# A change to a kernel

A Trainium2 kernel in raw Bass. Each change is traced through the code before it is run; then its result is given, and at the end why.

## The inputs

From the reference program:

~~~python
kernel_name = 'mk_conv_preact_d2_conv_nchw128_485cb5'
~~~

The reference program's inputs, by name, type and shape:

~~~text
x: float32 [16, 128, 128, 128]
L0_conv_w_in: float32 [256, 128]
L0_conv_b_in: float32 [256]
L0_conv_kg_w1: float32 [256, 256]
L0_conv_kg_b1: float32 [256]
L0_conv_kg_w2: float32 [2304, 256]
L0_conv_kg_b2: float32 [2304]
L0_conv_w_out: float32 [128, 256]
L0_conv_b_out: float32 [128]
L1_conv_freq_mask: float32 [1, 128, 1, 1]
L1_conv_amp_w: float32 [128, 128]
L1_conv_amp_b: float32 [128]
L1_conv_phase_w: float32 [128, 128]
L1_conv_phase_b: float32 [128]
~~~

## The kernel

This version passes the check below. Parts that the changes do not touch are left out, as marked.

~~~python
import concourse.bass as bass
from concourse import mybir
from contextlib import ExitStack
F32 = mybir.dt.float32
F16 = mybir.dt.float16
ALU = mybir.AluOpType
ACT = mybir.ActivationFunctionType
B, C, H, W = 16, 128, 128, 128
HID = 2 * C
TAPS = 9
ROWS = 8
SP = ROWS * W
TP = SP // 2
STRIPS = H // ROWS
N = B * STRIPS
PW = W + 2
RING = 32
XS_SLOTS = 24
LAG1 = 19
SIDE = 40
CW = W - SIDE
STATS = (B - 1) * STRIPS
GROUP = 4
EPS = 1e-5
def conv_preact_kernel(nc, x, w_in_t, b_in, w1_t, b1, w2_t, b2, w_out_t, b_out, mask, amp_w, amp_b,
                       ph_w, ph_b, cos_m, sin_m, group_m, ident_m, valid_m, out):
    ctx = ExitStack()
    with ctx:
        def sb(name, shape, dt=F32):
            return ctx.enter_context(nc.sbuf_tensor(name, shape, dt))
        def pb(name, shape):
            return ctx.enter_context(nc.psum_tensor(name, shape, F32))
        def sem(name):
            return ctx.enter_context(nc.semaphore(name))
        vectors = sb("vectors", [C, 320])
        taken = [0]
        def few(n):
            taken[0] += n
            return vectors[:, taken[0] - n:taken[0]]
        X = sb("X", [C, XS_SLOTS * SP])
        XS = sb("XS", [C, SP])
        hi = sb("hi", [C, RING + 2, PW], F16)
        lo = sb("lo", [C, RING + 2, PW], F16)
        xh = sb("xh", [C, RING + 2, PW])
        side = sb("side", [C, RING + 2, SIDE + 2])
        junk = sb("junk", [C, 3, SP], F16)
        wm = sb("wm", [C, 2, 2, SP])
        zt = sb("zt", [C, 2, TP])
        w2p = sb("w2p", [C, 2, 2, TAPS, HID], F16)
# ... lines 50 to 65 left out
        bk = few(TAPS)
# ... lines 67 to 73 left out
        beta = few(2)
        bp = [few(2), few(2)]
        kk = [few(2 * TAPS), few(2 * TAPS)]
        sumx, sqx = few(STRIPS), few(STRIPS)
        sum1, sq1 = few(4 * STRIPS), few(STRIPS)
        pooled = few(2)
        pm = few(4)
        hcx = few(2)
        kraw = few(4 * TAPS)
        st = {}
        for who in ("x", "1"):
            st[who] = {k: few(n) for k, n in
                       (("agg", 2), ("gm", 2), ("t", 1), ("v", 1), ("ln", 1), ("r0", 1), ("r", 1), ("mm", 2))}
# ... lines 87 to 93 left out
        accB = pb("accB", [C, SP])
        psBO = pb("psBO", [C, 2, TP])
        psB, psO = psBO[:, 0, :], psBO[:, 1, :]
# ... lines 97 to 103 left out
        s_zero = sem("s_zero")
        s_valid = sem("s_valid")
        s_hi = sem("s_hi")
        s_lo = sem("s_lo")
        s_xm = sem("s_xm")
        s_xe = sem("s_xe")
        s_cv = sem("s_cv")
        s_tap = sem("s_tap")
        s_st = sem("s_st")
        s_kb0 = sem("s_kb0")
        s_ks0 = sem("s_ks0")
        s_wa = sem("s_wa")
        s_wB = sem("s_wB")
# ... lines 117 to 123 left out
        s_sx = sem("s_sx")
        s_bx = sem("s_bx")
        s_b1 = sem("s_b1")
# ... lines 127 to 147 left out
        s_beta = sem("s_beta")
# ... lines 149 to 171 left out
        def strip(n):
            return X[:, n % XS_SLOTS * SP:(n % XS_SLOTS + 1) * SP]
        def half(n, t):
            return strip(n)[:, t * TP:(t + 1) * TP]
        def rows_of(ap):
            return ap.rearrange("p (r c) -> p r c", c=W)
        def conv_out(t):
            return psA[:, t, 0:4 * CW].rearrange("p (r c) -> p r c", c=CW)
        def conv_mish(n, t):
            return rows_of(wm[:, n % 2, 0, t * TP:(t + 1) * TP])[:, :, SIDE:W]
        def side_out():
            return accS[:, 0:ROWS * SIDE].rearrange("p (r c) -> p r c", c=SIDE)
        def stat_strips(n):
            if n < 5:
                return (2 * n, 2 * n + 1)
            return (n + 5,) if n + 5 < STATS else ()
        def small_bank(t):
            return psA[:, t, :]
        def early_bank(n, t):
            return ((psB, psO), (psL[:], psA[:, 1, :]))[n][t]
        def early_side(n):
            return (accS[:, 0:ROWS * (SIDE + 1)], accB[:, 0:ROWS * (SIDE + 1)])[n]
        def final_pair(s):
            return (accB[:], psA[:].rearrange("p t c -> p (t c)"), psBO[:].rearrange("p t c -> p (t c)"))[s % 3]
        def final_z(s):
            return wm[:, s // 2 % 2, s % 2, :]
        @block.sync
        def _(eng):
            def load_x(n):
                b, s = n // STRIPS, n % STRIPS
                if n >= XS_SLOTS:
                    m = n - XS_SLOTS
                    eng.wait_ge(s_out[m % 4], 16 * (m // 4 + 1))
                else:
                    eng.wait_ge(s_w2l, 2)
                eng.dma_start(strip(n), x[b, :, s * SP:(s + 1) * SP]).then_inc(s_xin[n % 4], 16)
            def load_stat(c):
                if c > 0:
                    eng.wait_ge(s_sx, c)
                    eng.wait_ge(s_bx, c)
                b, s = 1 + c // STRIPS, c % STRIPS
                eng.dma_start(XS[:], x[b, :, s * SP:(s + 1) * SP]).then_inc(s_sin, 16)
            def store(m):
                b, s = m // STRIPS, m % STRIPS
                eng.wait_ge(s_add, 2 * m + 2)
                eng.dma_start(out[b, :, s * SP:(s + 1) * SP], strip(m)).then_inc(s_out[m % 4], 16)
# ... lines 218 to 225 left out
            for n in range(N):
                if n >= LAG1 + 1:
                    store(n - LAG1 - 1)
                if STRIPS <= n + 4 < N:
                    load_x(n + 4)
                for c in stat_strips(n):
                    if c + 1 < STATS:
                        load_stat(c + 1)
# ... lines 234 to 244 left out
        def _(eng):
            act = nc.scalar.activation
            def moments(who, i):
# ... lines 248 to 250 left out
                eng.wait_ge(s_bx if who == "x" else s_b1, STRIPS * (i if who == "x" else i + 1))
                if i > (who == "x"):
                    eng.wait_ge(hk[who + "pool"], i)
                act(junk[:, 2, 0:sums.shape[1]], sums[:], ACT.Copy, scale=1.0 / (H * W), accum_out=agg[:, 0:1])
                act(junk[:, 2, 2 * STRIPS:3 * STRIPS], squares[:], ACT.Copy, scale=1.0 / (H * W),
                    accum_out=agg[:, 1:2]).then_inc(hk[who + "mom"], 1)
                eng.wait_ge(hk[who + "mom"], i + 1)
            def stats_group(who, i, ps):
                eng.wait_ge(hk[who + "gps"], i + 1)
                act(st[who]["gm"][:], ps[:, 0:2], ACT.Copy).then_inc(hk[who + "gsb"], 1)
# ... lines 261 to 266 left out
            def pooled_out(i, ps):
                eng.wait_ge(s_pps, i + 1)
                act(pm[:], ps[:, 0:4], ACT.Copy).then_inc(s_psb, 1)
# ... lines 270 to 275 left out
            def kernels_out(i, ps):
                eng.wait_ge(s_kps, i + 1)
                act(kraw[:], ps[:, 0:4 * TAPS], ACT.Copy).then_inc(s_ksb, 1)
            def bias_out(i, ps):
                eng.wait_ge(s_tps, i + 1)
                act(vb[:, i % 2, :], ps[0:64, 0:C], ACT.Copy).then_inc(s_vst, 1)
                act(junk[:, 2, 0:TAPS], bk[:], ACT.Copy, accum_out=beta[:, i % 2:i % 2 + 1]).then_inc(s_beta, 1)
                eng.wait_ge(s_beta, i + 1)
            def taps_high(i, u):
                eng.wait_ge(s_wt, 3 * i + u + 1)
                act(wa[:, i % 2, 0, 3 * u * C:3 * (u + 1) * C], wtmp[:], ACT.Copy).then_inc(s_wsh, 1)
# ... lines 287 to 289 left out
            def layer1_bias(i, ps):
                eng.wait_ge(s_lps, i + 1)
                act(lb[:, i % 2:i % 2 + 1], ps[:, 0:1], ACT.Identity, bias=cl[:, 0:1], scale=-1.0).then_inc(s_lb, 1)
            def edge_row(ring, n, src, bias=None):
                s, j, pw = n % STRIPS, n % 4, ring.shape[2]
                if s == 0:
                    act(ring[:, 0, :], zero.broadcast_to([C, pw]), ACT.Copy)
                elif s == STRIPS - 1:
                    act(ring[:, RING + 1, :], zero.broadcast_to([C, pw]), ACT.Copy)
                elif j == 0 or j == 3:
                    dst = ring[:, RING + 1 if j == 0 else 0, 1:(1 + W if pw == PW else pw)]
                    if bias is None:
                        act(dst, src, ACT.Copy)
                    else:
                        act(dst, src, ACT.Identity, bias=bias)
            def cast(n):
                if n < STRIPS:
                    eng.wait_ge(s_first[n], 16)
                else:
                    eng.wait_ge(s_xin[n % 4], 16 * (n // 4 - 3))
                if n >= 3:
                    eng.wait_ge(s_cv, 2 * (n - 3) + 1)
                if n >= 4:
                    eng.wait_ge(s_xm, 3 * (n - 4) + 3)
                xs, j = rows_of(strip(n)), n % 4
                edge_row(hi, n, xs[:, 0 if j == 0 else ROWS - 1, :])
                act(hi[:, 8 * j + 1:8 * j + 9, 1:1 + W], xs, ACT.Copy).then_inc(s_hi, 1)
            def evacuate(n, t, bank=None):
                eng.wait_ge(s_xm, 3 * n + t + 1)
                i, j = n // STRIPS, n % 4
                if t == 0:
                    if n >= 3:
                        eng.wait_ge(s_tap, 8 * (n - 2))
                    if n % STRIPS == 0:
                        eng.wait_ge(s_pl, i + 1)
                ps = rows_of(psB if bank is None else bank)
                b1 = bp[i % 2][:, 1:2]
                if (j == 0 and t == 0) or (j == 3 and t == 1):
                    edge_row(xh, n, ps[:, t * 3, :], bias=b1)
                r0 = 8 * j + 4 * t + 1
                act(xh[:, r0:r0 + 4, 1:1 + W], ps, ACT.Identity, bias=b1).then_inc(s_xe, 1)
            def evacuate_side(n, at=None):
                eng.wait_ge(s_xm, 3 * n + 3)
                if n >= 3:
                    eng.wait_ge(s_st, 8 * (n - 2))
                i, j = n // STRIPS, n % 4
                ps = (psB[:, 0:ROWS * (SIDE + 1)] if at is None else at).rearrange("p (r c) -> p r c", c=SIDE + 1)
                b0 = bp[i % 2][:, 0:1]
                edge_row(side, n, ps[:, 0 if j == 0 else ROWS - 1, :], bias=b0)
                act(side[:, 8 * j + 1:8 * j + 9, 1:2 + SIDE], ps, ACT.Identity, bias=b0).then_inc(s_xe, 1)
            def first_tap_b(n):
                i, j = n // STRIPS, n % 4
                eng.wait_ge(s_xe, min(3 * n + (6 if n == 0 else 5), 3 * N))
                eng.wait_ge(s_kk, i + 1)
                if n >= 1:
                    eng.wait_ge(s_wB, n)
                act(rows_of(accB[:]), xh[:, 8 * j:8 * j + 8, 0:W], ACT.Copy,
                    scale=kk[i % 2][:, TAPS:TAPS + 1]).then_inc(s_kb0, 1)
            def first_tap_side(n):
                i, j = n // STRIPS, n % 4
                eng.wait_ge(s_xe, min(3 * n + 6, 3 * N))
                eng.wait_ge(s_kk, i + 1)
                if n >= 1:
                    eng.wait_ge(s_wS, n)
                act(side_out(), side[:, 8 * j:8 * j + 8, 0:SIDE], ACT.Copy,
                    scale=kk[i % 2][:, 0:1]).then_inc(s_ks0, 1)
            def mish_conv(n, t):
                if n >= 2:
                    eng.wait_ge(s_om, 2 * (n - 2) + t + 1)
                eng.wait_ge(s_cv, 2 * n + t + 1)
                par = n // STRIPS % 2
                act(conv_mish(n, t), conv_out(t), ACT.Mish, bias=beta[:, par:par + 1]).then_inc(s_wa, 1)
# ... lines 362 to 366 left out
            def mish_taps(n):
                if n >= 2:
                    eng.wait_ge(s_om, 2 * (n - 1))
                eng.wait_ge(s_tap, 8 * (n + 1))
                act(wm[:, n % 2, 1, :], accB[:], ACT.Mish).then_inc(s_wB, 1)
            def sum_x(c):
                eng.wait_ge(s_sin, 16 * (c + 1))
                if c >= 1:
                    eng.wait_ge(s_sx, c)
                    if c % STRIPS == 0:
                        eng.wait_ge(hk["xmom"], c // STRIPS + 1)
                act(junk[:, 0, :], XS[:], ACT.Copy, accum_out=sumx[:, c % STRIPS:c % STRIPS + 1]).then_inc(s_sx, 1)
            def squares_x(c):
                if c >= 1:
                    eng.wait_ge(s_bx, c)
                act(junk[:, 1, :], XS[:], ACT.Square, accum_out=sqx[:, c % STRIPS:c % STRIPS + 1]).then_inc(s_bx, 1)
            def squares_1(n):
                s = n % STRIPS
                eng.wait_ge(s_x1, 2 * n + 2)
                if n >= 1:
                    eng.wait_ge(s_b1, n)
                act(junk[:, 2, :], strip(n), ACT.Square, accum_out=sq1[:, s:s + 1]).then_inc(s_b1, 1)
            def relu(m, t):
                i = m // STRIPS
                if m % STRIPS + t == 0:
                    eng.wait_ge(s_lb, i + 1)
                eng.wait_ge(s_lm, 2 * m + t + 1)
                if m >= 1:
                    eng.wait_ge(s_add, 2 * m + t - 1)
                act(zt[:, t, :], psL[:], ACT.Relu, bias=lb[:, i % 2:i % 2 + 1]).then_inc(s_re, 1)
# ... lines 397 to 403 left out
            act(lt[:], small_bank(0)[:, 0:C], ACT.Copy, scale=1.0 / C)
            act(cl[:], small_bank(0)[:, C:C + 1], ACT.Copy, scale=1.0 / C).then_inc(s_j, 1)
            eng.wait_ge(s_j, 2)
            eng.wait_ge(s_zero, 7)
            cast(0)
            cast(1)
            stats_group("x", 0, small_bank(0))
# ... lines 411 to 422 left out
                for t in range(2):
                    evacuate(n, t, early_bank(n, t))
                evacuate_side(n, early_side(n))
            first_tap_b(0)
            def slot(n):
                b, s, m = n // STRIPS, n % STRIPS, n - LAG1
                if s == 11 and b < B - 1:
# ... lines 430 to 451 left out
                if s == 15 and b < B - 1:
                    taps_high(b + 1, 0)
                    taps_high(b + 1, 1)
                mish_conv(n, 0)
                if m >= 0:
                    relu(m, 0)
                stats = stat_strips(n)
                for c in stats[0:1]:
                    sum_x(c)
                if n + 2 < N:
                    evacuate(n + 2, 0)
                for c in stats[0:1]:
                    squares_x(c)
                if b < B - 1:
                    if s == 11:
# ... lines 467 to 476 left out
                if n + 2 < N:
                    evacuate(n + 2, 1)
                mish_taps(n)
                if n + 1 < N:
                    first_tap_b(n + 1)
                if n + 2 < N:
                    evacuate_side(n + 2)
                if s == 15 and b < B - 1:
# ... lines 485 to 510 left out
        def _(eng):
# ... lines 512 to 548 left out
            def layer1_mean(i, ps):
                eng.wait_ge(hk["1r"], i + 1)
                mm(ps[:, 0:1], lt[:], st["1"]["mm"][:, 1:2], start=True, stop=True).then_inc(s_lps, 1)
            def conv(n, t, taps):
                i, s, j = n // STRIPS, n % STRIPS, n % 4
                o, r0 = conv_out(t), 8 * j + 4 * t
                for tap in taps:
                    if s + t == 0 and tap % 3 == 0:
                        eng.wait_ge(s_wsl, 3 * i + tap // 3 + 1)
                    dy, dx = tap // 3, tap % 3
                    wh = wa[:, i % 2, 0, tap * C:(tap + 1) * C]
                    wl = wa[:, i % 2, 1, tap * C:(tap + 1) * C]
                    xhi = hi[:, r0 + dy:r0 + dy + 4, SIDE + dx:dx + W]
                    xlo = lo[:, r0 + dy:r0 + dy + 4, SIDE + dx:dx + W]
                    mm(o, wh, xhi, start=(tap == 0), stop=False)
                    mm(o, wh, xlo, start=False, stop=False)
                    last = mm(o, wl, xhi, start=False, stop=(tap == TAPS - 1))
                    if tap == 0:
                        if s + t == 0:
                            mm(o, vb[:, i % 2, :], valid[:, 0:4, :], start=False, stop=False)
                        elif s == STRIPS - 1 and t == 1:
                            mm(o, vb[:, i % 2, :], valid[:, 2:6, :], start=False, stop=False)
                        else:
                            mm(o[:, :, CW - 1:CW], vb[:, i % 2, :], valid[:, 1:5, CW - 1:CW], start=False, stop=False)
                    if tap == TAPS - 1:
                        last.then_inc(s_cv, 1)
            def product_b(n, t, bank=None):
                i, j = n // STRIPS, n % 4
                if t == 0:
                    eng.wait_ge(s_lo, n + 1)
                    if n % STRIPS == 0:
                        eng.wait_ge(s_wbl, i + 1)
                if bank is None:
                    eng.wait_ge(s_xe, 3 * n + t)
                o, r0 = psB if bank is None else bank, 8 * j + 4 * t + 1
                xhi = hi[:, r0:r0 + 4, 1:1 + W]
                xlo = lo[:, r0:r0 + 4, 1:1 + W]
                mm(o, wb[:, i % 2, 0, C:HID], xhi, start=True, stop=False)
                mm(o, wb[:, i % 2, 0, C:HID], xlo, start=False, stop=False)
                mm(o, wb[:, i % 2, 1, C:HID], xhi, start=False, stop=True).then_inc(s_xm, 1)
            def product_side(n, at=None):
                i, j = n // STRIPS, n % 4
                if at is None:
                    eng.wait_ge(s_xe, 3 * n + 2)
                o = psB[:, 0:ROWS * (SIDE + 1)] if at is None else at
                xhi = hi[:, 8 * j + 1:8 * j + 9, 1:2 + SIDE]
                xlo = lo[:, 8 * j + 1:8 * j + 9, 1:2 + SIDE]
                mm(o, wb[:, i % 2, 0, 0:C], xhi, start=True, stop=False)
                mm(o, wb[:, i % 2, 0, 0:C], xlo, start=False, stop=False)
                mm(o, wb[:, i % 2, 1, 0:C], xhi, start=False, stop=True).then_inc(s_xm, 1)
# ... lines 599 to 607 left out
            def layer1(m, t):
                i = m // STRIPS
                if m % STRIPS + t == 0:
                    eng.wait_ge(s_lpt, i + 1)
                if m + t >= 1:
                    eng.wait_ge(s_re, 2 * m + t)
                mm(psL[:], lpt[:, i % 2, :], half(m, t), start=True, stop=True).then_inc(s_lm, 1)
# ... lines 615 to 640 left out
            def small_0(n):
                b, s = n // STRIPS, n % STRIPS
                if 13 <= s and b < B - 1:
                    eng.wait_ge(s_wa, 2 * n)
                    if s == 13:
                        hidden(b + 1, small_bank(1))
                    if s == 14:
                        bias_rows(b + 1, small_bank(1))
                    if s == 15:
                        spread(b + 1, 1, small_bank(1))
            def bank_1_free(n):
                b, s = n // STRIPS, n % STRIPS
                if n == 0:
                    eng.wait_ge(s_xe, 5)
                else:
                    eng.wait_ge(s_wa, 2 * n)
                if b < B - 1:
                    if s == 13:
                        eng.wait_ge(s_hcx, b + 2)
                    if s == 14:
                        eng.wait_ge(s_vst, b + 2)
                    if s == 15:
                        eng.wait_ge(s_wt, 3 * (b + 1) + 2)
            def small_1(n):
                b, s = n // STRIPS, n % STRIPS
                if b < B - 1 and 11 <= s:
                    eng.wait_ge(s_wa, 2 * n + 1)
                    if s == 11:
                        group_moments("x", b + 1, small_bank(0))
                    if s == 12:
                        pooled_products(b + 1, small_bank(0))
                    if s == 13:
                        kernels(b + 1, small_bank(0))
                    if s == 14:
                        spread(b + 1, 0, small_bank(0))
                    if s == 15:
                        spread(b + 1, 2, small_bank(0))
                if b >= 1 and s in (1, 2):
                    eng.wait_ge(s_wa, 2 * n + 1)
                    if s == 1:
                        group_moments("1", b - 1, small_bank(0))
                    if s == 2:
                        layer1_mean(b - 1, small_bank(0))
# ... lines 684 to 705 left out
            def slot(n):
                m = n - LAG1
                bank_0_free(n)
                if n % STRIPS == 0:
                    eng.wait_ge(s_vst, n // STRIPS + 1)
                eng.wait_ge(s_lo, min(n + 2, N))
                conv(n, 0, range(5))
                small_0(n)
                conv(n, 0, range(5, TAPS))
                if m >= 0:
                    layer1(m, 0)
                if n >= 1:
                    product_out(n - 1, 0)
                if n + 2 < N:
                    product_b(n + 2, 0)
                bank_1_free(n)
                conv(n, 1, range(5))
                small_1(n)
                if n + 2 < N:
                    product_b(n + 2, 1)
                conv(n, 1, range(5, TAPS))
                if n + 2 < N:
                    product_side(n + 2)
                if m >= 0:
                    layer1(m, 1)
                if n >= 1:
                    product_out(n - 1, 1)
# ... lines 733 to 755 left out
        def _(eng):
            V = nc.vector
# ... lines 758 to 764 left out
            def tap_matrices(i, u, ps):
                eng.wait_ge(s_wn, i + 1)
                eng.wait_ge(s_kbc, 3 * i + u + 1)
                if 3 * i + u >= 1:
                    eng.wait_ge(s_wsl, 3 * i + u)
                V.tensor_tensor(wtmp[:].rearrange("p (k o) -> p k o", o=C),
                                ps[:, 0:3 * C].rearrange("p (k o) -> p k o", o=C),
                                wn[:, None, 0:C].broadcast_to([C, 3, C]), ALU.mult).then_inc(s_wt, 1)
            def tap(n, k):
                i, j = n // STRIPS, n % 4
                if k == 1:
                    eng.wait_ge(s_kb0, n + 1)
                else:
                    eng.wait_ge(s_tap, 8 * n + k - 1)
                dy, dx = k // 3, k % 3
                acc = rows_of(accB[:])
                V.scalar_tensor_tensor(out=acc, in0=xh[:, 8 * j + dy:8 * j + dy + 8, dx:dx + W],
                                       scalar=kk[i % 2][:, TAPS + k:TAPS + k + 1], in1=acc,
                                       op0=ALU.mult, op1=ALU.add).then_inc(s_tap, 1)
            def side_tap(n, k):
                i, j = n // STRIPS, n % 4
                if k == 1:
                    eng.wait_ge(s_ks0, n + 1)
                else:
                    eng.wait_ge(s_st, 8 * n + k - 1)
                dy, dx = k // 3, k % 3
                V.scalar_tensor_tensor(out=side_out(), in0=side[:, 8 * j + dy:8 * j + dy + 8, dx:dx + SIDE],
                                       scalar=kk[i % 2][:, k:k + 1], in1=side_out(),
                                       op0=ALU.mult, op1=ALU.add).then_inc(s_st, 1)
            def residual(n, t):
                eng.wait_ge(s_om, 2 * n + t + 1)
                i, s = n // STRIPS, n % STRIPS
                if i >= 2 and s + t == 0:
                    eng.wait_ge(hk["1mom"], i - 1)
                k = i % 2 * 2 * STRIPS + 2 * s + t
                V.scalar_tensor_tensor(out=half(n, t), in0=psO, scalar=boutp[:, 0:1], in1=half(n, t),
                                       op0=ALU.add, op1=ALU.add, accum_out=sum1[:, k:k + 1]).then_inc(s_x1, 1)
            V.memset(hi[:], 0.0).then_inc(s_zero, 1)
            V.memset(lo[:], 0.0).then_inc(s_zero, 1)
            V.memset(xh[:], 0.0).then_inc(s_zero, 1)
            V.memset(zero, 0.0).then_inc(s_zero, 1)
            V.memset(bx[:], 0.0).then_inc(s_zero, 1)
# ... lines 807 to 820 left out
            def slot(n):
                b, s = n // STRIPS, n % STRIPS
                build = b < B - 1
                tap(n, 1)
                if n >= 2:
                    residual(n - 2, 1)
                tap(n, 2)
                if s == 15 and build:
                    tap_matrices(b + 1, 1, small_bank(1))
                tap(n, 3)
                tap(n, 4)
                tap(n, 5)
                side_tap(n, 1)
                tap(n, 6)
                side_tap(n, 2)
                tap(n, 7)
                side_tap(n, 3)
                tap(n, 8)
                side_tap(n, 4)
                if s == 14 and build:
                    tap_matrices(b + 1, 0, small_bank(0))
                if s == 15 and build:
                    tap_matrices(b + 1, 2, small_bank(0))
                side_tap(n, 5)
                if n >= 1:
                    residual(n - 1, 0)
                side_tap(n, 6)
                side_tap(n, 7)
                side_tap(n, 8)
            for n in range(N):
                slot(n)
# ... lines 852 to 859 left out
        def _(eng):
            P = nc.gpsimd
            s_px, s_p1 = s_chain["x"], s_chain["1"]
            def variance(who, i, s):
                d = st[who]
                eng.wait_ge(hk[who + "gsb"], i + 1)
                P.tensor_tensor(d["t"][:], d["gm"][:, 0:1], d["gm"][:, 0:1], ALU.mult).then_inc(s, 1)
                eng.wait_ge(s, 7 * i + 1)
                P.tensor_tensor(d["t"][:], d["gm"][:, 1:2], d["t"][:], ALU.subtract).then_inc(s, 1)
                eng.wait_ge(s, 7 * i + 2)
                P.tensor_scalar(d["v"][:], d["t"][:], EPS, None, ALU.add).then_inc(hk[who + "var"], 1)
            def rstd(who, i, s):
                d = st[who]
                eng.wait_ge(hk[who + "r0"], i + 1)
                P.tensor_tensor(d["t"][:], d["r0"][:], d["r0"][:], ALU.mult).then_inc(s, 1)
                eng.wait_ge(s, 7 * i + 3)
                P.tensor_tensor(d["t"][:], d["t"][:], d["v"][:], ALU.mult).then_inc(s, 1)
                eng.wait_ge(s, 7 * i + 4)
                P.tensor_scalar(d["t"][:], d["t"][:], -0.5, 1.5, ALU.mult, ALU.add).then_inc(s, 1)
                eng.wait_ge(s, 7 * i + 5)
                P.tensor_tensor(d["r"][:], d["r0"][:], d["t"][:], ALU.mult).then_inc(s, 1)
                P.tensor_tensor(d["mm"][:, 0:1], d["agg"][:, 0:1], d["gm"][:, 0:1], ALU.subtract).then_inc(hk[who + "pool"], 1)
                eng.wait_ge(s, 7 * i + 6)
                eng.wait_ge(hk[who + "pool"], i + 1)
                P.tensor_tensor(d["mm"][:, 0:1], d["mm"][:, 0:1], d["r"][:], ALU.mult).then_inc(s, 1)
                P.tensor_tensor(d["mm"][:, 1:2], d["gm"][:, 0:1], d["r"][:], ALU.mult).then_inc(hk[who + "r"], 1)
                eng.wait_ge(s, 7 * i + 7)
                eng.wait_ge(hk[who + "r"], i + 1)
# ... lines 888 to 899 left out
            def kernel_bias(i):
                k2 = kk[i % 2]
                eng.wait_ge(s_ksb, i + 1)
                kv = kraw[:].rearrange("p (k a) -> p a k", a=2)
                P.tensor_tensor(k2[:], kv[:, 0, :], kv[:, 1, :], ALU.add).then_inc(s_ks, 1)
                eng.wait_ge(s_ks, i + 1)
                P.tensor_tensor(k2[:], k2[:], b2p[:], ALU.add).then_inc(s_kk, 1)
                eng.wait_ge(s_kk, i + 1)
                eng.wait_ge(s_pl, i + 1)
                P.tensor_scalar(bk[:], k2[:, 0:TAPS], bp[i % 2][:, 0:1], None, ALU.mult).then_inc(s_bst, 1)
                eng.wait_ge(s_bst, 2 * i + 1)
                P.tensor_copy(bh[:], bk[:]).then_inc(s_bst, 1)
                eng.wait_ge(s_bst, 2 * i + 2)
                P.tensor_copy(bx[:, 0:TAPS], bh[:])
                P.tensor_tensor(bx[:, 32:32 + TAPS], bk[:], bh[:], ALU.subtract).then_inc(s_bxr, 1)
            def taps_low(i, u):
                eng.wait_ge(s_wsh, 3 * i + u + 1)
                part = slice(3 * u * C, 3 * (u + 1) * C)
                P.tensor_tensor(wa[:, i % 2, 1, part], wtmp[:], wa[:, i % 2, 0, part], ALU.subtract).then_inc(s_wsl, 1)
# ... lines 919 to 921 left out
            def fold_1(i):
                P.tensor_scalar(lpt[:, i % 2, :], lt[:], st["1"]["r"][:, 0:1], None, ALU.mult).then_inc(s_lpt, 1)
            def cast(n):
                s, j = n % STRIPS, n % 4
                eng.wait_ge(s_hi, n + 1)
                xs = rows_of(strip(n))
                if s == 0:
                    P.memset(lo[:, 0, :], 0.0)
                elif s == STRIPS - 1:
                    P.memset(lo[:, RING + 1, :], 0.0)
                elif j in (0, 3):
                    p, r = (RING + 1, 0) if j == 0 else (0, ROWS - 1)
                    P.tensor_tensor(lo[:, p, 1:1 + W], xs[:, r, :], hi[:, p, 1:1 + W], ALU.subtract)
                P.tensor_tensor(lo[:, 8 * j + 1:8 * j + 9, 1:1 + W], xs,
                                hi[:, 8 * j + 1:8 * j + 9, 1:1 + W], ALU.subtract).then_inc(s_lo, 1)
            def add(m, t):
                eng.wait_ge(s_re, 2 * m + t + 1)
                P.tensor_tensor(half(m, t), half(m, t), zt[:, t, :], ALU.add).then_inc(s_add, 1)
            eng.wait_ge(s_const, 16 * len(consts))
            eng.wait_ge(s_zero, 7)
            cast(0)
            cast(1)
            variance("x", 0, s_px)
# ... lines 945 to 949 left out
            kernel_bias(0)
            for u in range(3):
                taps_low(0, u)
            def slot(n):
                b, s, m = n // STRIPS, n % STRIPS, n - LAG1
                if m >= 1:
                    add(m - 1, 1)
                if n + 2 < N:
                    cast(n + 2)
                if b < B - 1:
                    if s == 12:
                        rstd("x", b + 1, s_px)
                        fold(b + 1)
                    if s == 13:
                        hidden_low(b + 1)
                        weights_low(b + 1)
                    if s == 15:
                        taps_low(b + 1, 0)
                        taps_low(b + 1, 1)
                if s == 2 and b >= 1:
                    rstd("1", b - 1, s_p1)
                    fold_1(b - 1)
                if m >= 0:
                    add(m, 0)
                if b < B - 1:
                    if s == 11:
                        variance("x", b + 1, s_px)
                    if s == 12:
                        pool_bias(b + 1)
                    if s == 13:
                        kernel_bias(b + 1)
                    if s == 15:
                        taps_low(b + 1, 2)
                if s == 1 and b >= 1:
                    variance("1", b - 1, s_p1)
# ... lines 985 to 1022 left out
    for tap in range(TAPS):
        dy, dx = tap // 3, tap % 3
# ... lines 1025 to 1036 left out
def kernel(**inputs):
# ... lines 1038 to 1042 left out
    for name, a in _layout(inputs).items():
        arrays[f"in_{name}_dram"] = a
        args[name] = nc.dram_tensor(f"in_{name}_dram", a.shape, mybir.dt.from_np(a.dtype), kind="ExternalInput").ap()
    out = nc.dram_tensor("out_0_dram", (B, C, H * W), F32, kind="ExternalOutput").ap()
# ... lines 1047 to 1050 left out
~~~

## The check

Each version is built for the chip and then run in the instruction-level simulator with its race detector on. The run must end, and the outputs must be finite and agree with the reference within bounds. A version can fail by a data race, a semaphore race, a deadlock, NaN or inf, wrong values, a read of memory that it has not written, or a refusal by the build. The simulator fills memory that was never written with NaN and refuses most reads of bytes that still belong to an earlier tile.

## Change 1, to the kernel above

~~~diff
--- before.py
+++ after.py
@@ -15,9 +15,11 @@
 N = B * STRIPS
 PW = W + 2
 RING = 32
-XS_SLOTS = 24
+XS_SLOTS = 23
 LAG1 = 19
-SIDE = 40
+SIDE = 50
+EXTRA = 1
+NB = TAPS - 1 - EXTRA
 CW = W - SIDE
 STATS = (B - 1) * STRIPS
 GROUP = 4
@@ -32,18 +34,19 @@
             return ctx.enter_context(nc.psum_tensor(name, shape, F32))
         def sem(name):
             return ctx.enter_context(nc.semaphore(name))
-        vectors = sb("vectors", [C, 320])
+        vectors = sb("vectors", [C, 304])
         taken = [0]
         def few(n):
             taken[0] += n
             return vectors[:, taken[0] - n:taken[0]]
         X = sb("X", [C, XS_SLOTS * SP])
         XS = sb("XS", [C, SP])
-        hi = sb("hi", [C, RING + 2, PW], F16)
-        lo = sb("lo", [C, RING + 2, PW], F16)
+        hi = sb("hi", [C, RING, W], F16)
+        lo = sb("lo", [C, RING, W], F16)
         xh = sb("xh", [C, RING + 2, PW])
         side = sb("side", [C, RING + 2, SIDE + 2])
-        junk = sb("junk", [C, 3, SP], F16)
+        tsum = sb("tsum", [C, SP])
+        tprod = sb("tprod", [C, SP])
         wm = sb("wm", [C, 2, 2, SP])
         zt = sb("zt", [C, 2, TP])
         w2p = sb("w2p", [C, 2, 2, TAPS, HID], F16)
@@ -80,6 +83,7 @@
         pm = few(4)
         hcx = few(2)
         kraw = few(4 * TAPS)
+        spent = few(3 * STRIPS)
         st = {}
         for who in ("x", "1"):
             st[who] = {k: few(n) for k, n in
@@ -110,7 +114,9 @@
         s_cv = sem("s_cv")
         s_tap = sem("s_tap")
         s_st = sem("s_st")
-        s_kb0 = sem("s_kb0")
+        s_t0 = sem("s_t0")
+        s_t1 = sem("s_t1")
+        s_ta = sem("s_ta")
         s_ks0 = sem("s_ks0")
         s_wa = sem("s_wa")
         s_wB = sem("s_wB")
@@ -226,8 +232,8 @@
             for n in range(N):
                 if n >= LAG1 + 1:
                     store(n - LAG1 - 1)
-                if STRIPS <= n + 4 < N:
-                    load_x(n + 4)
+                if STRIPS <= n + 3 < N:
+                    load_x(n + 3)
                 for c in stat_strips(n):
                     if c + 1 < STATS:
                         load_stat(c + 1)
@@ -251,8 +257,8 @@
                 eng.wait_ge(s_bx if who == "x" else s_b1, STRIPS * (i if who == "x" else i + 1))
                 if i > (who == "x"):
                     eng.wait_ge(hk[who + "pool"], i)
-                act(junk[:, 2, 0:sums.shape[1]], sums[:], ACT.Copy, scale=1.0 / (H * W), accum_out=agg[:, 0:1])
-                act(junk[:, 2, 2 * STRIPS:3 * STRIPS], squares[:], ACT.Copy, scale=1.0 / (H * W),
+                act(spent[:, 0:sums.shape[1]], sums[:], ACT.Copy, scale=1.0 / (H * W), accum_out=agg[:, 0:1])
+                act(spent[:, 2 * STRIPS:3 * STRIPS], squares[:], ACT.Copy, scale=1.0 / (H * W),
                     accum_out=agg[:, 1:2]).then_inc(hk[who + "mom"], 1)
                 eng.wait_ge(hk[who + "mom"], i + 1)
             def stats_group(who, i, ps):
@@ -279,7 +285,7 @@
             def bias_out(i, ps):
                 eng.wait_ge(s_tps, i + 1)
                 act(vb[:, i % 2, :], ps[0:64, 0:C], ACT.Copy).then_inc(s_vst, 1)
-                act(junk[:, 2, 0:TAPS], bk[:], ACT.Copy, accum_out=beta[:, i % 2:i % 2 + 1]).then_inc(s_beta, 1)
+                act(spent[:, 0:TAPS], bk[:], ACT.Copy, accum_out=beta[:, i % 2:i % 2 + 1]).then_inc(s_beta, 1)
                 eng.wait_ge(s_beta, i + 1)
             def taps_high(i, u):
                 eng.wait_ge(s_wt, 3 * i + u + 1)
@@ -290,7 +296,7 @@
             def layer1_bias(i, ps):
                 eng.wait_ge(s_lps, i + 1)
                 act(lb[:, i % 2:i % 2 + 1], ps[:, 0:1], ACT.Identity, bias=cl[:, 0:1], scale=-1.0).then_inc(s_lb, 1)
-            def edge_row(ring, n, src, bias=None):
+            def edge_row(ring, n, src, bias):
                 s, j, pw = n % STRIPS, n % 4, ring.shape[2]
                 if s == 0:
                     act(ring[:, 0, :], zero.broadcast_to([C, pw]), ACT.Copy)
@@ -298,10 +304,7 @@
                     act(ring[:, RING + 1, :], zero.broadcast_to([C, pw]), ACT.Copy)
                 elif j == 0 or j == 3:
                     dst = ring[:, RING + 1 if j == 0 else 0, 1:(1 + W if pw == PW else pw)]
-                    if bias is None:
-                        act(dst, src, ACT.Copy)
-                    else:
-                        act(dst, src, ACT.Identity, bias=bias)
+                    act(dst, src, ACT.Identity, bias=bias)
             def cast(n):
                 if n < STRIPS:
                     eng.wait_ge(s_first[n], 16)
@@ -311,15 +314,14 @@
                     eng.wait_ge(s_cv, 2 * (n - 3) + 1)
                 if n >= 4:
                     eng.wait_ge(s_xm, 3 * (n - 4) + 3)
-                xs, j = rows_of(strip(n)), n % 4
-                edge_row(hi, n, xs[:, 0 if j == 0 else ROWS - 1, :])
-                act(hi[:, 8 * j + 1:8 * j + 9, 1:1 + W], xs, ACT.Copy).then_inc(s_hi, 1)
+                j = n % 4
+                act(hi[:, 8 * j:8 * j + 8, :], rows_of(strip(n)), ACT.Copy).then_inc(s_hi, 1)
             def evacuate(n, t, bank=None):
                 eng.wait_ge(s_xm, 3 * n + t + 1)
                 i, j = n // STRIPS, n % 4
                 if t == 0:
                     if n >= 3:
-                        eng.wait_ge(s_tap, 8 * (n - 2))
+                        eng.wait_ge(s_tap, NB * (n - 2))
                     if n % STRIPS == 0:
                         eng.wait_ge(s_pl, i + 1)
                 ps = rows_of(psB if bank is None else bank)
@@ -337,14 +339,22 @@
                 b0 = bp[i % 2][:, 0:1]
                 edge_row(side, n, ps[:, 0 if j == 0 else ROWS - 1, :], bias=b0)
                 act(side[:, 8 * j + 1:8 * j + 9, 1:2 + SIDE], ps, ACT.Identity, bias=b0).then_inc(s_xe, 1)
-            def first_tap_b(n):
+            def tap_product(n, k):
                 i, j = n // STRIPS, n % 4
-                eng.wait_ge(s_xe, min(3 * n + (6 if n == 0 else 5), 3 * N))
+                eng.wait_ge(s_xe, 3 * n + 2)
                 eng.wait_ge(s_kk, i + 1)
-                if n >= 1:
-                    eng.wait_ge(s_wB, n)
-                act(rows_of(accB[:]), xh[:, 8 * j:8 * j + 8, 0:W], ACT.Copy,
-                    scale=kk[i % 2][:, TAPS:TAPS + 1]).then_inc(s_kb0, 1)
+                if k == 0:
+                    if n >= 1:
+                        eng.wait_ge(s_tap, NB * (n - 1) + 1)
+                    dst, done = tsum, s_t0
+                else:
+                    if k >= 2:
+                        eng.wait_ge(s_ta, EXTRA * n + k - 1)
+                    elif n >= 3:
+                        eng.wait_ge(s_b1, n - 2)
+                    dst, done = tprod, s_t1
+                act(rows_of(dst[:]), xh[:, 8 * j:8 * j + 8, k:k + W], ACT.Copy,
+                    scale=kk[i % 2][:, TAPS + k:TAPS + k + 1]).then_inc(done, 1)
             def first_tap_side(n):
                 i, j = n // STRIPS, n % 4
                 eng.wait_ge(s_xe, min(3 * n + 6, 3 * N))
@@ -367,7 +377,7 @@
             def mish_taps(n):
                 if n >= 2:
                     eng.wait_ge(s_om, 2 * (n - 1))
-                eng.wait_ge(s_tap, 8 * (n + 1))
+                eng.wait_ge(s_tap, NB * (n + 1))
                 act(wm[:, n % 2, 1, :], accB[:], ACT.Mish).then_inc(s_wB, 1)
             def sum_x(c):
                 eng.wait_ge(s_sin, 16 * (c + 1))
@@ -375,17 +385,17 @@
                     eng.wait_ge(s_sx, c)
                     if c % STRIPS == 0:
                         eng.wait_ge(hk["xmom"], c // STRIPS + 1)
-                act(junk[:, 0, :], XS[:], ACT.Copy, accum_out=sumx[:, c % STRIPS:c % STRIPS + 1]).then_inc(s_sx, 1)
+                act(XS[:], XS[:], ACT.Copy, accum_out=sumx[:, c % STRIPS:c % STRIPS + 1]).then_inc(s_sx, 1)
             def squares_x(c):
-                if c >= 1:
-                    eng.wait_ge(s_bx, c)
-                act(junk[:, 1, :], XS[:], ACT.Square, accum_out=sqx[:, c % STRIPS:c % STRIPS + 1]).then_inc(s_bx, 1)
+                eng.wait_ge(s_sx, c + 1)
+                act(XS[:], XS[:], ACT.Square, accum_out=sqx[:, c % STRIPS:c % STRIPS + 1]).then_inc(s_bx, 1)
             def squares_1(n):
                 s = n % STRIPS
                 eng.wait_ge(s_x1, 2 * n + 2)
-                if n >= 1:
+                eng.wait_ge(s_ta, EXTRA * min(n + 3, N))
+                if n >= N - 2:
                     eng.wait_ge(s_b1, n)
-                act(junk[:, 2, :], strip(n), ACT.Square, accum_out=sq1[:, s:s + 1]).then_inc(s_b1, 1)
+                act(tprod[:], strip(n), ACT.Square, accum_out=sq1[:, s:s + 1]).then_inc(s_b1, 1)
             def relu(m, t):
                 i = m // STRIPS
                 if m % STRIPS + t == 0:
@@ -404,7 +414,7 @@
             act(lt[:], small_bank(0)[:, 0:C], ACT.Copy, scale=1.0 / C)
             act(cl[:], small_bank(0)[:, C:C + 1], ACT.Copy, scale=1.0 / C).then_inc(s_j, 1)
             eng.wait_ge(s_j, 2)
-            eng.wait_ge(s_zero, 7)
+            eng.wait_ge(s_zero, 5)
             cast(0)
             cast(1)
             stats_group("x", 0, small_bank(0))
@@ -423,7 +433,8 @@
                 for t in range(2):
                     evacuate(n, t, early_bank(n, t))
                 evacuate_side(n, early_side(n))
-            first_tap_b(0)
+            for k in range(EXTRA + 1):
+                tap_product(0, k)
             def slot(n):
                 b, s, m = n // STRIPS, n % STRIPS, n - LAG1
                 if s == 11 and b < B - 1:
@@ -452,6 +463,9 @@
                 if s == 15 and b < B - 1:
                     taps_high(b + 1, 0)
                     taps_high(b + 1, 1)
+                if n + 1 < N:
+                    tap_product(n + 1, 0)
+                    tap_product(n + 1, 1)
                 mish_conv(n, 0)
                 if m >= 0:
                     relu(m, 0)
@@ -460,6 +474,9 @@
                     sum_x(c)
                 if n + 2 < N:
                     evacuate(n + 2, 0)
+                if n + 1 < N:
+                    for k in range(2, EXTRA + 1):
+                        tap_product(n + 1, k)
                 for c in stats[0:1]:
                     squares_x(c)
                 if b < B - 1:
@@ -477,8 +494,6 @@
                 if n + 2 < N:
                     evacuate(n + 2, 1)
                 mish_taps(n)
-                if n + 1 < N:
-                    first_tap_b(n + 1)
                 if n + 2 < N:
                     evacuate_side(n + 2)
                 if s == 15 and b < B - 1:
@@ -549,28 +564,37 @@
             def layer1_mean(i, ps):
                 eng.wait_ge(hk["1r"], i + 1)
                 mm(ps[:, 0:1], lt[:], st["1"]["mm"][:, 1:2], start=True, stop=True).then_inc(s_lps, 1)
-            def conv(n, t, taps):
-                i, s, j = n // STRIPS, n % STRIPS, n % 4
-                o, r0 = conv_out(t), 8 * j + 4 * t
-                for tap in taps:
-                    if s + t == 0 and tap % 3 == 0:
+            ORDER = (4, 0, 1, 2, 3, 5, 6, 7, 8)
+            def pieces(n, t, dy):
+                s, j = n % STRIPS, n % 4
+                rows = [r for r in range(4) if 0 <= 8 * s + 4 * t + r + dy - 1 < H]
+                at = [(8 * j + 4 * t + r + dy - 1) % RING for r in rows]
+                cut = [q for q in range(1, len(rows)) if at[q] != at[q - 1] + 1]
+                ends = [0] + cut + [len(rows)]
+                return [(rows[a], at[a], e - a) for a, e in zip(ends, ends[1:])]
+            def conv(n, t, part):
+                i, s = n // STRIPS, n % STRIPS
+                o = conv_out(t)
+                for tap in ORDER[part]:
+                    if s + t == 0 and tap in (4, 6):
                         eng.wait_ge(s_wsl, 3 * i + tap // 3 + 1)
                     dy, dx = tap // 3, tap % 3
+                    cols = CW - (dx == 2)
                     wh = wa[:, i % 2, 0, tap * C:(tap + 1) * C]
                     wl = wa[:, i % 2, 1, tap * C:(tap + 1) * C]
-                    xhi = hi[:, r0 + dy:r0 + dy + 4, SIDE + dx:dx + W]
-                    xlo = lo[:, r0 + dy:r0 + dy + 4, SIDE + dx:dx + W]
-                    mm(o, wh, xhi, start=(tap == 0), stop=False)
-                    mm(o, wh, xlo, start=False, stop=False)
-                    last = mm(o, wl, xhi, start=False, stop=(tap == TAPS - 1))
-                    if tap == 0:
+                    for w, src in ((wh, hi), (wh, lo), (wl, hi)):
+                        todo = pieces(n, t, dy)
+                        for r, at, q in todo:
+                            last = mm(o[:, r:r + q, 0:cols], w, src[:, at:at + q, SIDE + dx - 1:SIDE + dx - 1 + cols],
+                                      start=(tap == ORDER[0] and w is wh and src is hi), stop=(tap == ORDER[-1] and w is wl and r == todo[-1][0]))
+                    if tap == ORDER[0]:
                         if s + t == 0:
                             mm(o, vb[:, i % 2, :], valid[:, 0:4, :], start=False, stop=False)
                         elif s == STRIPS - 1 and t == 1:
                             mm(o, vb[:, i % 2, :], valid[:, 2:6, :], start=False, stop=False)
                         else:
                             mm(o[:, :, CW - 1:CW], vb[:, i % 2, :], valid[:, 1:5, CW - 1:CW], start=False, stop=False)
-                    if tap == TAPS - 1:
+                    if tap == ORDER[-1]:
                         last.then_inc(s_cv, 1)
             def product_b(n, t, bank=None):
                 i, j = n // STRIPS, n % 4
@@ -580,9 +604,9 @@
                         eng.wait_ge(s_wbl, i + 1)
                 if bank is None:
                     eng.wait_ge(s_xe, 3 * n + t)
-                o, r0 = psB if bank is None else bank, 8 * j + 4 * t + 1
-                xhi = hi[:, r0:r0 + 4, 1:1 + W]
-                xlo = lo[:, r0:r0 + 4, 1:1 + W]
+                o, r0 = psB if bank is None else bank, 8 * j + 4 * t
+                xhi = hi[:, r0:r0 + 4, :]
+                xlo = lo[:, r0:r0 + 4, :]
                 mm(o, wb[:, i % 2, 0, C:HID], xhi, start=True, stop=False)
                 mm(o, wb[:, i % 2, 0, C:HID], xlo, start=False, stop=False)
                 mm(o, wb[:, i % 2, 1, C:HID], xhi, start=False, stop=True).then_inc(s_xm, 1)
@@ -591,8 +615,8 @@
                 if at is None:
                     eng.wait_ge(s_xe, 3 * n + 2)
                 o = psB[:, 0:ROWS * (SIDE + 1)] if at is None else at
-                xhi = hi[:, 8 * j + 1:8 * j + 9, 1:2 + SIDE]
-                xlo = lo[:, 8 * j + 1:8 * j + 9, 1:2 + SIDE]
+                xhi = hi[:, 8 * j:8 * j + 8, 0:SIDE + 1]
+                xlo = lo[:, 8 * j:8 * j + 8, 0:SIDE + 1]
                 mm(o, wb[:, i % 2, 0, 0:C], xhi, start=True, stop=False)
                 mm(o, wb[:, i % 2, 0, 0:C], xlo, start=False, stop=False)
                 mm(o, wb[:, i % 2, 1, 0:C], xhi, start=False, stop=True).then_inc(s_xm, 1)
@@ -709,9 +733,9 @@
                 if n % STRIPS == 0:
                     eng.wait_ge(s_vst, n // STRIPS + 1)
                 eng.wait_ge(s_lo, min(n + 2, N))
-                conv(n, 0, range(5))
+                conv(n, 0, slice(0, 5))
                 small_0(n)
-                conv(n, 0, range(5, TAPS))
+                conv(n, 0, slice(5, TAPS))
                 if m >= 0:
                     layer1(m, 0)
                 if n >= 1:
@@ -719,11 +743,11 @@
                 if n + 2 < N:
                     product_b(n + 2, 0)
                 bank_1_free(n)
-                conv(n, 1, range(5))
+                conv(n, 1, slice(0, 5))
                 small_1(n)
                 if n + 2 < N:
                     product_b(n + 2, 1)
-                conv(n, 1, range(5, TAPS))
+                conv(n, 1, slice(5, TAPS))
                 if n + 2 < N:
                     product_side(n + 2)
                 if m >= 0:
@@ -770,16 +794,22 @@
                 V.tensor_tensor(wtmp[:].rearrange("p (k o) -> p k o", o=C),
                                 ps[:, 0:3 * C].rearrange("p (k o) -> p k o", o=C),
                                 wn[:, None, 0:C].broadcast_to([C, 3, C]), ALU.mult).then_inc(s_wt, 1)
-            def tap(n, k):
-                i, j = n // STRIPS, n % 4
-                if k == 1:
-                    eng.wait_ge(s_kb0, n + 1)
+            def tap(n, q):
+                i, j, k = n // STRIPS, n % 4, EXTRA + q
+                if q == 1:
+                    eng.wait_ge(s_ta, EXTRA * (n + 1))
+                    if n >= 1:
+                        eng.wait_ge(s_wB, n)
                 else:
-                    eng.wait_ge(s_tap, 8 * n + k - 1)
+                    eng.wait_ge(s_tap, NB * n + q - 1)
                 dy, dx = k // 3, k % 3
-                acc = rows_of(accB[:])
-                V.scalar_tensor_tensor(out=acc, in0=xh[:, 8 * j + dy:8 * j + dy + 8, dx:dx + W],
-                                       scalar=kk[i % 2][:, TAPS + k:TAPS + k + 1], in1=acc,
+                if q == 1 and EXTRA < 2:
+                    eng.wait_ge(s_xe, 3 * n + 2)
+                if dy == 2:
+                    eng.wait_ge(s_xe, min(3 * n + 4, 3 * N))
+                V.scalar_tensor_tensor(out=rows_of(accB[:]), in0=xh[:, 8 * j + dy:8 * j + dy + 8, dx:dx + W],
+                                       scalar=kk[i % 2][:, TAPS + k:TAPS + k + 1],
+                                       in1=rows_of((tsum if q == 1 else accB)[:]),
                                        op0=ALU.mult, op1=ALU.add).then_inc(s_tap, 1)
             def side_tap(n, k):
                 i, j = n // STRIPS, n % 4
@@ -799,8 +829,6 @@
                 k = i % 2 * 2 * STRIPS + 2 * s + t
                 V.scalar_tensor_tensor(out=half(n, t), in0=psO, scalar=boutp[:, 0:1], in1=half(n, t),
                                        op0=ALU.add, op1=ALU.add, accum_out=sum1[:, k:k + 1]).then_inc(s_x1, 1)
-            V.memset(hi[:], 0.0).then_inc(s_zero, 1)
-            V.memset(lo[:], 0.0).then_inc(s_zero, 1)
             V.memset(xh[:], 0.0).then_inc(s_zero, 1)
             V.memset(zero, 0.0).then_inc(s_zero, 1)
             V.memset(bx[:], 0.0).then_inc(s_zero, 1)
@@ -824,28 +852,27 @@
                 tap(n, 1)
                 if n >= 2:
                     residual(n - 2, 1)
+                side_tap(n, 1)
                 tap(n, 2)
+                side_tap(n, 2)
                 if s == 15 and build:
                     tap_matrices(b + 1, 1, small_bank(1))
                 tap(n, 3)
+                side_tap(n, 3)
                 tap(n, 4)
+                side_tap(n, 4)
                 tap(n, 5)
-                side_tap(n, 1)
-                tap(n, 6)
-                side_tap(n, 2)
-                tap(n, 7)
-                side_tap(n, 3)
-                tap(n, 8)
-                side_tap(n, 4)
+                side_tap(n, 5)
                 if s == 14 and build:
                     tap_matrices(b + 1, 0, small_bank(0))
                 if s == 15 and build:
                     tap_matrices(b + 1, 2, small_bank(0))
-                side_tap(n, 5)
+                tap(n, 6)
+                side_tap(n, 6)
+                tap(n, 7)
+                side_tap(n, 7)
                 if n >= 1:
                     residual(n - 1, 0)
-                side_tap(n, 6)
-                side_tap(n, 7)
                 side_tap(n, 8)
             for n in range(N):
                 slot(n)
@@ -922,23 +949,21 @@
             def fold_1(i):
                 P.tensor_scalar(lpt[:, i % 2, :], lt[:], st["1"]["r"][:, 0:1], None, ALU.mult).then_inc(s_lpt, 1)
             def cast(n):
-                s, j = n % STRIPS, n % 4
+                j = n % 4
                 eng.wait_ge(s_hi, n + 1)
-                xs = rows_of(strip(n))
-                if s == 0:
-                    P.memset(lo[:, 0, :], 0.0)
-                elif s == STRIPS - 1:
-                    P.memset(lo[:, RING + 1, :], 0.0)
-                elif j in (0, 3):
-                    p, r = (RING + 1, 0) if j == 0 else (0, ROWS - 1)
-                    P.tensor_tensor(lo[:, p, 1:1 + W], xs[:, r, :], hi[:, p, 1:1 + W], ALU.subtract)
-                P.tensor_tensor(lo[:, 8 * j + 1:8 * j + 9, 1:1 + W], xs,
-                                hi[:, 8 * j + 1:8 * j + 9, 1:1 + W], ALU.subtract).then_inc(s_lo, 1)
+                P.tensor_tensor(lo[:, 8 * j:8 * j + 8, :], rows_of(strip(n)), hi[:, 8 * j:8 * j + 8, :],
+                                ALU.subtract).then_inc(s_lo, 1)
+            def tap_add(n, k):
+                eng.wait_ge(s_t0, n + 1)
+                eng.wait_ge(s_t1, EXTRA * n + k)
+                if k >= 2:
+                    eng.wait_ge(s_ta, EXTRA * n + k - 1)
+                P.tensor_tensor(tsum[:], tsum[:], tprod[:], ALU.add).then_inc(s_ta, 1)
             def add(m, t):
                 eng.wait_ge(s_re, 2 * m + t + 1)
                 P.tensor_tensor(half(m, t), half(m, t), zt[:, t, :], ALU.add).then_inc(s_add, 1)
             eng.wait_ge(s_const, 16 * len(consts))
-            eng.wait_ge(s_zero, 7)
+            eng.wait_ge(s_zero, 5)
             cast(0)
             cast(1)
             variance("x", 0, s_px)
@@ -950,12 +975,17 @@
             kernel_bias(0)
             for u in range(3):
                 taps_low(0, u)
+            for k in range(1, EXTRA + 1):
+                tap_add(0, k)
             def slot(n):
                 b, s, m = n // STRIPS, n % STRIPS, n - LAG1
+                eng.wait_ge(s_tap, NB * n + 1)
                 if m >= 1:
                     add(m - 1, 1)
                 if n + 2 < N:
                     cast(n + 2)
+                if n + 1 < N:
+                    tap_add(n + 1, 1)
                 if b < B - 1:
                     if s == 12:
                         rstd("x", b + 1, s_px)
@@ -971,6 +1001,9 @@
                     fold_1(b - 1)
                 if m >= 0:
                     add(m, 0)
+                if n + 1 < N:
+                    for k in range(2, EXTRA + 1):
+                        tap_add(n + 1, k)
                 if b < B - 1:
                     if s == 11:
                         variance("x", b + 1, s_px)
~~~

### Trace

1. The hunks, in the diff's order.
 - Constants: `XS_SLOTS` 24 to 23, `SIDE` 40 to 50 (so `CW` goes 88 to 78), `EXTRA = 1`, `NB` = 9-1-1 = 7.
 - Buffers: `vectors` 304 wide, `hi`/`lo` lose halo and padding, `junk` goes, `tsum`, `tprod` and `spent` (48 columns) arrive.
 - Semaphores: `s_kb0` out; `s_t0`, `s_t1`, `s_ta` in.
 - Sync: `load_x(n + 3)` for `n + 4`.
 - Scalar: `spent` for `junk`, no halo in `cast`, `tap_product` for `first_tap_b`, in-place `sum_x`/`squares_x`, `squares_1` into `tprod`, `s_zero` 7 to 5, new calls in `slot`.
 - Tensor: `ORDER`, `pieces`, new slices in `conv` and the products.
 - Vector: `tap(n, q)` counts by `NB`, two memsets go, slot order changes.
 - GpSimd: plain `cast`, new `tap_add`, a wait on `s_tap` opening each slot, new calls.

2. Space. Per partition: X -4096, hi and lo -1296, side +1360, junk -6144, tsum and tprod +8192, vectors -64. The net of these is -2048 bytes, so the allocation shrinks. The printed `few` calls take 277 columns, leaving 27 of 304 for those in left-out lines, which cannot be counted here. `accS` holds 8*51 = 408 of 512 floats in a bank, and `conv_out` uses 4*78 = 312. Both fit.

3. X ring with 23 slots. At trip n, `store(n - 20)` precedes `load_x(n + 3)`, which waits for the store of m = n+3-23 = n-20. The store needs `add(n-20, 1)`, issued in GpSimd slot n, and the loaded strip is cast in slot n+1. The counts agree. Strip 16 is loaded at n = 13, and `16 * (n // 4 - 3)` is 16. Any setup use of X is left out.

4. Does the new `conv` cover the right pixels? `ORDER[0]` is tap 4, dy = dx = 1: all four rows, all 78 columns, one piece, `start=True`. Later taps only accumulate, as the Trainium skill's PSUM page requires after the first matmul clears the written bits.
 - n = 0, t = 0, dy = 0: rows 1..3 at 0..2.
 - n = 4, t = 0, dy = 0: at = 31,0,1,2, two pieces.
 - n = 3, t = 1, dy = 2: at = 29,30,31,0, cut at 3.
 - n = 15, t = 1, dy = 2: row 3 drops.
 With dx = 2 the last column is dropped, and columns 51..127 are read. `tap in (4, 6)` waits for weight thirds 2 and 3, covering taps 0..5 and 6..8. `cast(n)` overwrites strip n-4, whose last reader is `conv(n-3, 0)`, held by `2 * (n - 3) + 1`. Sound.

5. XS in place: `squares_x` waits `s_sx` c+1 before overwriting, and the next load waits both counters. The removed `s_bx` wait is implied by that load. Nothing loose here.

6. `xh` and `accB`. `tap_product(n, k)` with k = 0, 1 reads rows 8j..8j+7, written by count 3n+2. Taps with dy = 2 wait 3n+4, the first half of strip n+1. `evacuate` now counts 7(n-2), matching seven taps per strip. `accB` is `early_side(1)`: is the dropped wait for 6 a hazard? `tap(0, 1)` waits `s_ta`, fed by `tap_product(0, 1)`, which ScalarE runs after `evacuate_side(1)`. The PSUM page calls the ScalarE queue strict FIFO, and the printed code relies on a later increment covering an earlier instruction (`lt` before `cl`'s `s_j`). It closes on that chain.

7. `tsum` and `tprod` reuse. `tap_product(n, 0)` waits `NB * (n - 1) + 1`, so `tap(n-1, 1)` has read `tsum`, and that tap waited for `tap_add(n-1, 1)`, freeing `tprod`. `squares_1(n)` waits `s_ta` n+3, and `tap_product(n, 1)` waits `s_b1` n-2. This is consistent if `squares_1(n-2)` is called before `tap_product(n+1, 1)` in slot n; its call is left out.

8. The new calls against their queue neighbours, in the slot where the next batch's weights are built: n = 15, b = 0, s = 15. Can the three engines all advance?
 - ScalarE: `taps_high(b + 1, 0)`, `taps_high(b + 1, 1)`, then the new `tap_product(n + 1, 0)` and `tap_product(n + 1, 1)`.
 - VectorE: `tap_matrices(b + 1, 1, small_bank(1))`, after `side_tap(n, 2)`.
 - GpSimd: `cast(n + 2)`, the new `tap_add(n + 1, 1)`, and only then `taps_low(b + 1, 0)` and `taps_low(b + 1, 1)`.

9. Values, with batch 0 leaving `s_wt` = `s_wsh` = `s_wsl` = 3.
 - VectorE slot 14 runs `tap_matrices(1, 0)`: it needs `s_wsl` 3, met, and raises `s_wt` to 4.
 - ScalarE slot 15: `taps_high(1, 0)` needs `s_wt` 4, met, and raises `s_wsh` to 4. `taps_high(1, 1)` needs `3 * i + u + 1` = 5.
 - `s_wt` 5 comes from `tap_matrices(1, 1)`, which waits `eng.wait_ge(s_wsl, 3 * i + u)` = 4 because `wtmp` is shared.
 - `s_wsl` 4 comes from `taps_low(1, 0)`, behind `tap_add(16, 1)` on GpSimd.
 - `tap_add(16, 1)` waits `s_t0` >= 17 and `s_t1` >= 17. `tap_product(0, ·)` gives 1 each, and slots 0..14 give strips 1..15, so both stand at 16. The seventeenth is `tap_product(16, ·)`, behind `taps_high(1, 1)` on ScalarE.
 The circle is `taps_high(1,1)` -> `tap_matrices(1,1)` -> `taps_low(1,0)` -> `tap_add(16,1)` -> `tap_product(16,·)` -> `taps_high(1,1)`.

10. Could another increment break the circle? `s_wsl` is raised only in `taps_low`; its printed calls are the startup ones for batch 0 and slot 15. `s_t0` and `s_t1` are raised only in `tap_product`, new in this diff, so every call is printed. The guards hold: b = 0 < 15 and n + 1 = 16 < 256. In the version before, GpSimd had no `tap_add` ahead of `taps_low`, so `taps_low(1, 0)` followed directly from `s_wsh` 4. The circle is new and independent of timing.

11. Remaining places. `s_zero` loses two memsets and both printed waits fall by two. `mish_taps` counts 7(n+1), which agrees. `side_tap(n, 1)` moves ahead of `tap_matrices(b + 1, 1)`; whether `first_tap_side` precedes `taps_high` is in left-out lines, but the circle does not need it.

12. Weighing: no printed line shows a build refusal, a race or a bad read before slot 15, and the arithmetic of conv and taps holds. The wait circle at n = 15 is met on every schedule, at the first batch boundary. The forecast is that the run stops there, with ScalarE, VectorE and GpSimd waiting on one another.

Verdict before the run: it deadlocks (chance of passing: 3 in 100).

### Result

The version deadlocked.

~~~text
DeadlockException: Deadlock detected!
simulate(): machine quiescent with 43 timeline(s) still parked — deadlock:
  core 0 I-155: parked on SemWait { wait: SyncWait { sync_type: semaphore, id: 148, ant_name: Some("s_sx"), wait_mode: sem_ge_imm, wait_value: Some(21), wait_reg: None }, receive_overhead_ns: 0 }
  core 0 I-17068: parked on SemWait { wait: SyncWait { sync_type: semaphore, id: 191, ant_name: Some("s_wt"), wait_mode: sem_ge_imm, wait_value: Some(5), wait_reg: None }, receive_overhead_ns: 29 }
~~~

## Trying a fix

Step 9 found this circle. The message's `s_wt` wait for 5 is TensorE's in `bank_1_free(15)`, for the same count that `taps_high(1, 1)` waits for; its `s_sx` wait for 21 is `load_stat(21)`, starved because `sum_x(20)` queues behind `taps_high(1, 1)`. The repair must issue `tap_product(16, ·)` before `taps_high`; moving GpSimd's `tap_add` instead would also reorder slots 2, 12 and 13.

~~~diff
--- before.py
+++ after.py
@@ -461,10 +461,10 @@
                 if s == 13 and b < B - 1:
                     weights_high(b + 1)
+                if n + 1 < N:
+                    tap_product(n + 1, 0)
+                    tap_product(n + 1, 1)
                 if s == 15 and b < B - 1:
                     taps_high(b + 1, 0)
                     taps_high(b + 1, 1)
-                if n + 1 < N:
-                    tap_product(n + 1, 0)
-                    tap_product(n + 1, 1)
                 mish_conv(n, 0)
                 if m >= 0:
~~~

`tap_product(16, ·)` needs `tap(15, 1)`, the strip's evacuations and `s_kk` 2, all ahead of the weight build, so `s_t0` and `s_t1` reach 17 and `taps_low(1, 0)` can run. Space and counts stay as they were. The risk is a hidden second circle: `side_tap(15, 1)` now precedes `tap_matrices(1, 1)`, and the call of `first_tap_side` is left out; it is likely ahead of `taps_high`. Later batches could also show a race. The balance favours a pass. Chance of passing: 82 in 100.

The patched version passed the check.

The run confirms that the reordered calls clear the circle in the simulator; the patched version was not run on a chip. The patch cures the fault. In each slot 15 with b < 15 the first two `taps_high` calls now also queue behind the waits of both products. "The repair must issue" is too strong: `tap_add(n + 1, 1)` below the two `taps_low` calls would open the circle too, and that place is still ahead of slot 2's calls, so slot 2 need not be reordered. The forecast's list of what `tap_product(16, ·)` needs left out `s_b1` at 14, raised by `squares_1(13)`, whose call is in left-out lines. On `first_tap_side` the forecast guessed at left-out lines.

## Why change 1 failed

The deciding rule is in the code: each engine meets its waits in program order, and a circle of such waits stops on every schedule. The Trainium skill's page on debugging hangs names an unsatisfiable set of semaphore waits as a cause of hangs, so a chip would hang too. Before the change, ScalarE and GpSimd traded no tap products, so nothing tied `taps_low(1, 0)` to the next strip's products.

The trace in hindsight. The forecast was right, and steps 8 to 10 decided it. The trace did not foresee the parked `s_sx` wait for 21, which only follows from the circle. Step 7 (where `squares_1` is called), step 11 (where `first_tap_side` is called), and parts of steps 2 and 3 rested on left-out lines and said so. The patched version's pass, with those lines unchanged, settles these doubts for the simulator only.

To carry over. When a change adds a producer on one engine and its consumer on another, place both against the handshakes already in those queues, and run the one slot where the rare weight build happens: a consumer ahead of `taps_low` and a producer behind `taps_high` close a circle.
